# Edge-phase hidden layer of the second GNN block: duplicated mean-attribute weights and activations on two partition ranges, reordered accumulation, and the matching load and semaphore counts

A Trainium2 kernel in raw Bass, reviewed for correctness before it was run.

## The reference

~~~python
import numpy as np
import jax
import jax.numpy as jnp
def _softmax(x, axis=-1):
    return jax.nn.softmax(x, axis=axis)
def _gelu(x):
    return jax.nn.gelu(x, approximate=True)
def _silu(x):
    return jax.nn.silu(x)
def _sigmoid(x):
    return jax.nn.sigmoid(x)
def _layernorm(x, axis=-1, eps=1e-05):
    m = jnp.mean(x, axis=axis, keepdims=True)
    v = jnp.var(x, axis=axis, keepdims=True)
    return (x - m) / jnp.sqrt(v + eps)
def _scatter_add(tgt, idx, src, axis=0):
    return tgt.at[idx].add(src)
def _segment_sum(src, seg, n):
    return jax.ops.segment_sum(src, seg, n)
kernel_name = 'mk_gnn_resnorm_d4_gnn_r64_811cbc'
def setup_inputs(seed: int=0):
    np.random.seed(seed)
    _w = jnp.asarray
    def _rec_inputs():
        import jax
        import jax.numpy as jnp
        _gk = jax.random.key(seed)
        x = -0.0003713 + 1 * jax.random.normal(jax.random.fold_in(_gk, 1), (100000, 128), jnp.float32)
        src = jax.random.randint(jax.random.fold_in(_gk, 2), (50000,), 0, 100000, jnp.int32)
        dst = jax.random.randint(jax.random.fold_in(_gk, 3), (50000,), 0, 100000, jnp.int32)
        _o = jnp.argsort(dst, stable=True)
        src = src[_o]
        dst = dst[_o]
        edge_attr_48 = 5.93493e-05 + 1.00006 * jax.random.normal(jax.random.fold_in(_gk, 13), (50000, 48), jnp.float32)
        edge_weight = jax.random.uniform(jax.random.fold_in(_gk, 15), (50000,), jnp.float32, 0.0, 1)
        return (x, src, dst, edge_attr_48, edge_weight)
    x, src, dst, edge_attr_48, edge_weight = _rec_inputs()
    def _L0_gnn_setup():
        import jax, jax.numpy as jnp
        import numpy as np
        N_NODES = 100000
        N_EDGES = 50000
        IN_C = 128
        OUT_C = 128
        K = 3
        def _spmm(edge_row, edge_col, edge_vals, Z):
            msgs = edge_vals[:, None] * Z[edge_col]
            return jax.ops.segment_sum(msgs, edge_row, num_segments=N_NODES)
        key = jax.random.key(seed)
        k1, k2, k3, k4, k5, k6 = jax.random.split(key, 6)
        X = jax.random.normal(k1, (N_NODES, IN_C), dtype=jnp.float32)
        edge_row = jax.random.randint(k2, (N_EDGES,), 0, N_NODES, dtype=jnp.int32)
        edge_col = jax.random.randint(k3, (N_EDGES,), 0, N_NODES, dtype=jnp.int32)
        edge_vals = jax.random.uniform(k4, (N_EDGES,), dtype=jnp.float32)
        fan_in = (K + 1) * IN_C
        bound = 1.0 / np.sqrt(fan_in)
        W = jax.random.uniform(k5, (fan_in, OUT_C), dtype=jnp.float32, minval=-bound, maxval=bound)
        b = jax.random.uniform(k6, (OUT_C,), dtype=jnp.float32, minval=-bound, maxval=bound)
        return {'X': X, 'edge_row': edge_row, 'edge_col': edge_col, 'edge_vals': edge_vals, 'W': W, 'b': b}
    _L0_gnn_all = _L0_gnn_setup()
    _L0_gnn_in = {k: v for k, v in _L0_gnn_all.items() if k in ('W', 'b')}
    del _L0_gnn_all
    def _L1_gnn_setup():
        import jax, jax.numpy as jnp
        import numpy as np
        N, E, NODE_D, EDGE_D, GLOB_D, HID, B = (100000, 25000, 128, 48, 16, 256, 64)
        key = jax.random.key(seed)
        ks = jax.random.split(key, 9)
        x = jax.random.normal(ks[0], (N, NODE_D), dtype=jnp.float32)
        edge_index = jax.random.randint(ks[1], (2, E), 0, N, dtype=jnp.int32)
        edge_attr = jax.random.normal(ks[2], (E, EDGE_D), dtype=jnp.float32)
        u = jax.random.normal(ks[3], (B, GLOB_D), dtype=jnp.float32)
        batch = jnp.sort(jax.random.randint(ks[4], (N,), 0, B, dtype=jnp.int32))
        in_dim = NODE_D + 3 * EDGE_D + GLOB_D
        s1 = 1.0 / np.sqrt(in_dim)
        s2 = 1.0 / np.sqrt(HID)
        W1 = jax.random.uniform(ks[5], (in_dim, HID), jnp.float32, -s1, s1)
        b1 = jax.random.uniform(ks[6], (HID,), jnp.float32, -s1, s1)
        W2 = jax.random.uniform(ks[7], (HID, NODE_D), jnp.float32, -s2, s2)
        b2 = jax.random.uniform(ks[8], (NODE_D,), jnp.float32, -s2, s2)
        return {'x': x, 'edge_index': edge_index, 'edge_attr': edge_attr, 'u': u, 'batch': batch, 'W1': W1, 'b1': b1, 'W2': W2, 'b2': b2}
    _L1_gnn_all = _L1_gnn_setup()
    _L1_gnn_in = {k: v for k, v in _L1_gnn_all.items() if k in ('u', 'W1', 'b1', 'W2', 'b2')}
    del _L1_gnn_all
    def _L2_gnn_setup():
        import jax, jax.numpy as jnp
        import numpy as np
        N = 50000
        E = 12500
        D_IN = 128
        HEADS = 2
        C = 64
        key = jax.random.key(seed)
        ks = jax.random.split(key, 10)
        scale = 1.0 / np.sqrt(D_IN)
        x = jax.random.normal(ks[0], (N, D_IN), dtype=jnp.float32)
        edge_index = jax.random.randint(ks[1], (2, E), 0, N, dtype=jnp.int64)
        Wq = jax.random.normal(ks[2], (D_IN, HEADS * C), dtype=jnp.float32) * scale
        Wk = jax.random.normal(ks[3], (D_IN, HEADS * C), dtype=jnp.float32) * scale
        Wv = jax.random.normal(ks[4], (D_IN, HEADS * C), dtype=jnp.float32) * scale
        Wskip = jax.random.normal(ks[5], (D_IN, HEADS * C), dtype=jnp.float32) * scale
        bq = jnp.zeros((HEADS * C,), dtype=jnp.float32)
        bk = jnp.zeros((HEADS * C,), dtype=jnp.float32)
        bv = jnp.zeros((HEADS * C,), dtype=jnp.float32)
        bskip = jnp.zeros((HEADS * C,), dtype=jnp.float32)
        return {'x': x, 'edge_index': edge_index, 'Wq': Wq, 'bq': bq, 'Wk': Wk, 'bk': bk, 'Wv': Wv, 'bv': bv, 'Wskip': Wskip, 'bskip': bskip}
    _L2_gnn_all = _L2_gnn_setup()
    _L2_gnn_in = {k: v for k, v in _L2_gnn_all.items() if k in ('Wq', 'bq', 'Wk', 'bk', 'Wv', 'bv', 'Wskip', 'bskip')}
    del _L2_gnn_all
    def _L3_gnn_setup():
        import jax, jax.numpy as jnp
        import numpy as np
        N_NODES = 100000
        D = 128
        N_EDGES = 25000
        N_LAYERS = 3
        def _spmm(vals, rows, cols, x, n):
            gathered = vals[:, None] * x[cols]
            return jax.ops.segment_sum(gathered, rows, num_segments=n)
        key = jax.random.key(seed)
        k1, k2, k3, k4 = jax.random.split(key, 4)
        emb = jax.random.normal(k1, (N_NODES, D), dtype=jnp.float32)
        vals = jax.random.uniform(k2, (N_EDGES,), dtype=jnp.float32)
        rows = jax.random.randint(k3, (N_EDGES,), 0, N_NODES, dtype=jnp.int64 if jax.config.jax_enable_x64 else jnp.int32)
        cols = jax.random.randint(k4, (N_EDGES,), 0, N_NODES, dtype=jnp.int64 if jax.config.jax_enable_x64 else jnp.int32)
        return {'emb': emb, 'vals': vals, 'rows': rows, 'cols': cols}
    _L3_gnn_all = _L3_gnn_setup()
    _L3_gnn_in = {k: v for k, v in _L3_gnn_all.items() if k in ()}
    del _L3_gnn_all
    return {'x': x, 'src': src, 'dst': dst, 'edge_attr_48': edge_attr_48, 'edge_weight': edge_weight, 'L0_gnn_W': _L0_gnn_in['W'], 'L0_gnn_b': _L0_gnn_in['b'], 'L1_gnn_u': _L1_gnn_in['u'], 'L1_gnn_W1': _L1_gnn_in['W1'], 'L1_gnn_b1': _L1_gnn_in['b1'], 'L1_gnn_W2': _L1_gnn_in['W2'], 'L1_gnn_b2': _L1_gnn_in['b2'], 'L2_gnn_Wq': _L2_gnn_in['Wq'], 'L2_gnn_bq': _L2_gnn_in['bq'], 'L2_gnn_Wk': _L2_gnn_in['Wk'], 'L2_gnn_bk': _L2_gnn_in['bk'], 'L2_gnn_Wv': _L2_gnn_in['Wv'], 'L2_gnn_bv': _L2_gnn_in['bv'], 'L2_gnn_Wskip': _L2_gnn_in['Wskip'], 'L2_gnn_bskip': _L2_gnn_in['bskip']}
def reference(x, src, dst, edge_attr_48, edge_weight, L0_gnn_W, L0_gnn_b, L1_gnn_u, L1_gnn_W1, L1_gnn_b1, L1_gnn_W2, L1_gnn_b2, L2_gnn_Wq, L2_gnn_bq, L2_gnn_Wk, L2_gnn_bk, L2_gnn_Wv, L2_gnn_bv, L2_gnn_Wskip, L2_gnn_bskip):
    import jax
    import jax.numpy as jnp
    def _L0_gnn_ref(X, edge_row, edge_col, edge_vals, W, b):
        import jax, jax.numpy as jnp
        import numpy as np
        N_NODES = 100000
        N_EDGES = 50000
        IN_C = 128
        OUT_C = 128
        K = 3
        def _spmm(edge_row, edge_col, edge_vals, Z):
            msgs = edge_vals[:, None] * Z[edge_col]
            return jax.ops.segment_sum(msgs, edge_row, num_segments=N_NODES)
        Zs = [X]
        Z = X
        for _ in range(K):
            Z = _spmm(edge_row, edge_col, edge_vals, Z)
            Zs.append(Z)
        H = jnp.concatenate(Zs, axis=1)
        return H @ W + b
    def _L1_gnn_ref(x, edge_index, edge_attr, u, batch, W1, b1, W2, b2):
        import jax, jax.numpy as jnp
        import numpy as np
        N, E, NODE_D, EDGE_D, GLOB_D, HID, B = (100000, 25000, 128, 48, 16, 256, 64)
        col = edge_index[1]
        n = x.shape[0]
        out1 = jax.ops.segment_sum(edge_attr, col, num_segments=n)
        mx = jax.ops.segment_max(edge_attr, col, num_segments=n)
        cnt = jax.ops.segment_sum(jnp.ones((edge_attr.shape[0],), edge_attr.dtype), col, num_segments=n)
        has = (cnt > 0)[:, None]
        out2 = jnp.where(has, mx, 0.0)
        out3 = out1 / jnp.maximum(cnt, 1.0)[:, None]
        feat = jnp.concatenate([x, out1, out2, out3, u[batch]], axis=1)
        h = jax.nn.relu(feat @ W1 + b1)
        out = h @ W2 + b2
        return out + x
    def _L2_gnn_ref(x, edge_index, Wq, bq, Wk, bk, Wv, bv, Wskip, bskip):
        import jax, jax.numpy as jnp
        import numpy as np
        N = 50000
        E = 12500
        D_IN = 128
        HEADS = 2
        C = 64
        n = x.shape[0]
        src, dst = (edge_index[0], edge_index[1])
        q = (x @ Wq + bq).reshape(n, HEADS, C)
        k = (x @ Wk + bk).reshape(n, HEADS, C)
        v = (x @ Wv + bv).reshape(n, HEADS, C)
        alpha = (q[dst] * k[src]).sum(-1) * (1.0 / np.sqrt(C)).astype(np.float32)
        m = jax.ops.segment_max(alpha, dst, num_segments=n)
        a = jnp.exp(alpha - m[dst])
        denom = jax.ops.segment_sum(a, dst, num_segments=n)
        agg = jax.ops.segment_sum(a[:, :, None] * v[src], dst, num_segments=n)
        agg = agg / jnp.maximum(denom, 1e-16)[:, :, None]
        out = agg.reshape(n, HEADS * C) + (x @ Wskip + bskip)
        return out
    def _L3_gnn_ref(emb, vals, rows, cols):
        import jax, jax.numpy as jnp
        import numpy as np
        N_NODES = 100000
        D = 128
        N_EDGES = 25000
        N_LAYERS = 3
        def _spmm(vals, rows, cols, x, n):
            gathered = vals[:, None] * x[cols]
            return jax.ops.segment_sum(gathered, rows, num_segments=n)
        n = emb.shape[0]
        side = _spmm(vals, rows, cols, emb, n)
        light_out = (emb + N_LAYERS * side) / (N_LAYERS + 1)
        return light_out
    edge_index = jnp.stack([src, dst])
    batch0 = jnp.zeros((100000,), jnp.int32)
    x = _layernorm(x + _L0_gnn_ref(x, src, dst, edge_weight, L0_gnn_W, L0_gnn_b), axis=-1)
    x = _layernorm(x + _L1_gnn_ref(x, edge_index, edge_attr_48, L1_gnn_u, batch0, L1_gnn_W1, L1_gnn_b1, L1_gnn_W2, L1_gnn_b2), axis=-1)
    x = _layernorm(x + _L2_gnn_ref(x, edge_index, L2_gnn_Wq, L2_gnn_bq, L2_gnn_Wk, L2_gnn_bk, L2_gnn_Wv, L2_gnn_bv, L2_gnn_Wskip, L2_gnn_bskip), axis=-1)
    x = _layernorm(x + _L3_gnn_ref(x, edge_weight, src, dst), axis=-1)
    return x
_drawn_inputs = setup_inputs
def setup_inputs(seed=0):
    import zlib
    import numpy as np
    out = dict(_drawn_inputs(seed))
    spreads = {'L2_gnn_bq': (0.0, 0.8),
     'L2_gnn_bk': (0.0, 0.8),
     'L2_gnn_bv': (0.0, 0.1),
     'L2_gnn_bskip': (0.0, 0.1)}
    factors = {'L1_gnn_b1': 7.074, 'L1_gnn_b2': 2.897}
    for name, (base, spread) in spreads.items():
        noise = np.random.default_rng([zlib.crc32(name.encode()), seed]).standard_normal(out[name].shape)
        drawn = base * np.exp(spread * noise) if base else spread * noise
        out[name] = jnp.asarray(drawn.astype(out[name].dtype))
    for name, factor in factors.items():
        out[name] = (out[name] * factor).astype(out[name].dtype)
    return out
~~~

## The kernel before

This version passed the check below.

Parts that the change does not touch are left out, as marked.

~~~python
from contextlib import ExitStack
import concourse.bass as bass
from concourse import mybir
F32 = mybir.dt.float32
BF16 = mybir.dt.bfloat16
I32 = mybir.dt.int32
I16 = mybir.dt.int16
ALU = mybir.AluOpType
ACT = mybir.ActivationFunctionType
AX = mybir.AxisListType
P = 128
T = 4
G = T * P
SL = 4
EPS = 1e-5
VAR4 = 1.0 + EPS / 1.5625
EPS4 = EPS * EPS / 1.5625
EPS25 = EPS / 1.5625
FMAX = 3.4028234e38
BIG = 1 << 23
AM = 64
LIST = 6
QB = 15
ZR = 1024
NODES, EDGES = 100000, 50000
def gnn_kernel(nc, x_fm, x_rows, src_g, dst_g, dnext_g, src_flat, dst_flat, w_flat, attr_fm,
               W0, b0, u, W1, b1, W2, b2, Wq, bq, Wk, bk, Wv, bv, Ws, bs, out):
    N_PAD = x_rows.shape[0]
    E_PAD = -(-EDGES // (2 * G)) * 2 * G
    EG = E_PAD // G
    NI = -(-NODES // (SL * G))
    EI = -(-EG // SL)
    EC = E_PAD // P
    EB = EC // T
    TI = SL * T
    AF = attr_fm.shape[0] - AM
    AK = AM + AF
    HID = W1.shape[1]
    HC = HID // P
    UF = u.shape[1]
    N2 = -(-EI // 2)
    N0 = NI - EI - N2
    LF = P
    while E_PAD > P * LF:
        LF *= 2
    LB = LF.bit_length() - 1
    TB = LB + 7
    RP = E_PAD // LF
    LJ = LF // P
    HALF = N_PAD // 2
    EH = E_PAD // 2
    N_X = NI * SL * G
# ... lines 53 to 55 left out
    with ctx:
        def sb(name, shape, dt=F32):
            return ctx.enter_context(nc.sbuf_tensor(name, shape, dt))
        def dram(name, shape, dt=F32):
            return nc.dram_tensor(name, shape, dt, kind="Internal").ap()
        AFTER = {
# ... lines 62 to 77 left out
        BASE = {n: first_of(n)[1] for n in AFTER}
# ... lines 79 to 81 left out
        def S(name, s=""):
            key = f"{first_of(name)[0]}{s if by_slot(name) else ''}"
            if key not in sems:
                sems[key] = ctx.enter_context(nc.semaphore(key))
            return sems[key]
        ZE = [dram(f"Z{k}E", [E_PAD + ZR, P]) for k in (1, 2)]
# ... lines 88 to 90 left out
        Y = dram("Y", [N_X + E_PAD, P])
        ZT = [dram(f"Z{k}T", [P, E_PAD]) for k in (1, 2)]
        ATT = dram("ATT", [AK, E_PAD])
        MNT = dram("MNT", [AF, E_PAD])
        X2DT = dram("X2DT", [P, E_PAD])
        PAIRS = {p: dram("rows_" + "_".join(p), [2, E_PAD]) for p in (
            ("same", "samem"), ("last", "notlast"))}
        ROWS = {n: t[k:k + 1, :] for p, t in PAIRS.items() for k, n in enumerate(p)}
        ROWS["s_same"] = dram("row_s_same", [1, E_PAD])
        ROWS["inv"] = dram("row_inv", [1, E_PAD])
        PAY = dram("PAY", [E_PAD, 4], I32)
        VQ = dram("VQ", [E_PAD, 1], I32)
        SROW = dram("SROW", [1, E_PAD + 2])
        cols_d = dram("cols_d", [3, P])
        bank = [ctx.enter_context(nc.psum_tensor(f"bank{b}", [P, T, P], F32)) for b in range(8)]
# ... lines 106 to 140 left out
        def early(name, shape, dt=F32):
            return prep_ctx.enter_context(nc.sbuf_tensor(name, shape, dt))
# ... lines 143 to 195 left out
        x1, x2, x3 = ([t[:, :, :] for t in x] for x in (x1s, x2s, x3s))
        x1T = slots("x1T", [P, G])
        hT = [slots(f"hT{c}_", [P, G]) for c in range(HC)]
        t2, x2T, x4 = slots("t2", [P, T, P]), slots("x2T", [P, T, P]), slots("x4", [P, T, P])
        zin = [slots(f"zin{k}_", [P, T, P]) for k in range(3)]
# ... lines 201 to 211 left out
        def flat(t):
            return t[:, :, :].rearrange("p t f -> p (t f)")
        att, mnt, atr = ([flat(a) for a in z] for z in zin)
        x2d = fB
        xg, atr_e, att_e = x4, atr, [flat(z) for z in zE]
        xs, qT, prod, dlt, dec, elt = x1T, hT[0], hT[1], att, mnt, atr
        aw, av, den, agg, aggn, own = [flat(t) for t in xT], f2B, zT, [flat(t) for t in zE], x2T, xT
        held = [[flat(z) for z in zE], [flat(x) for x in x1s], [flat(x) for x in x2s], [x[:, :] for x in x1T],
                *[[h[:, :] for h in hs] for hs in hT], *[[flat(z) for z in zs] for zs in zin], f2B, fmB,
                [flat(x) for x in x3s], [flat(x) for x in x2T]]
        HB = len(held)
        def epos(g):
            return bass.ds(g * G, G)
        def at(eng, name, s, count):
# ... lines 226 to 240 left out
        def void(eng, i, s, *counts):
            if not isinstance(i, int) or i * SL + s < EG:
                return False
            for name, done, n in counts:
                if by_slot(name):
# ... lines 246 to 255 left out
        PIECES, RUN = 28, 8
# ... lines 257 to 266 left out
        VA = (PB0 - 1) * V0
        VB = min(len(pay_blocks) - PB0, EI * SL) * V1 + max(EI * SL - (len(pay_blocks) - PB0), 0) * V2
# ... lines 269 to 276 left out
        def two(stage):
# ... lines 278 to 280 left out
            return both
        def steps(eng, n, *stages, unrolled=False, peeled=0):
            def iteration(i):
                for s in range(SL):
# ... lines 285 to 326 left out
        def _(sp):
# ... lines 328 to 331 left out
            E_ROW = E_PAD - LF
# ... lines 333 to 339 left out
            sp.dma_start(dstc[:, :], dst_flat[1:E_PAD + 1].rearrange("(p c) -> p c", p=P)).then_inc(S("ld_prep"), 16)
            sp.dma_start(dstn[:, :], dst_flat[2:E_PAD + 2].rearrange("(p c) -> p c", p=P)).then_inc(S("ld_prep"), 16)
            for t, a in ((gdst, dst_g), (gdn, dnext_g)):
                sp.dma_start(t[:, :], a[:, 0:EC]).then_inc(S("ld_prep"), 16)
            for t, a in ((W0I[:, :, :], W0.rearrange("(k p) n -> p k n", p=P)),
                         (W1x[:, :], W1[0:P, :]),
                         (W1u[:, :], W1[P + 3 * AF:P + 3 * AF + UF, :]),
                         (ucol[:, :], u[0:1, :].rearrange("a f -> f a")),
                         (b1c[:, :], b1.rearrange("(c p) -> p c", p=P)),
                         (W2s[:, :, :], W2.rearrange("(c p) n -> p c n", p=P)),
                         (Wqs[:, :], Wq), (Wks[:, :], Wk), (Wvs[:, :], Wv), (WsI[:, :], Ws),
                         (bqc[:, :], bq.rearrange("(p a) -> p a", a=1)),
                         (bkc[:, :], bk.rearrange("(p a) -> p a", a=1)),
                         (bvc[:, :], bv.rearrange("(p a) -> p a", a=1)),
                         (brow[:, 0, :], b0.rearrange("(a p) -> a p", a=1)),
                         (brow[:, 1, :], b2.rearrange("(a p) -> a p", a=1)),
                         (brow[:, 2, :], bs.rearrange("(a p) -> a p", a=1))):
                sp.dma_start(t, a).then_inc(S("ld_const"), 16)
            sp.wait_ge(S("init_w1"), 1)
            for t, a in ((W1a[0:AF, :], W1[P:P + AF, :]),
                         (W1a[AM:AK, :], W1[P + AF:P + 2 * AF, :]),
                         (W1m[0:AF, :], W1[P + 2 * AF:P + 3 * AF, :])):
                sp.dma_start(t, a).then_inc(S("ld_const"), 16)
            sp.wait_ge(S("ends"), 1)
            for r in range(2):
                sp.dma_start(SROW[:, r * (E_PAD + 1):r * (E_PAD + 1) + 1], ends[0:1, 0:1]).then_inc(S("st_srow"), 16)
            sp.wait_ge(S("init_zero"), 1)
            for k in range(2):
                sp.dma_start(ZE[k][0:ZR, :].rearrange("(p r) f -> p r f", p=P),
                             zrows[:, :].rearrange("p (o f) -> p o f", o=1).to_broadcast([P, ZR // P, P])
                             ).then_inc(S("zeroed"), 16)
            sp.wait_ge(S("keys_sorted"), 2 * (TB - LB) + 1)
            sp.dma_start(SROW[:, 1:E_PAD + 1].rearrange("a (p f) -> (a p) f", f=LF), sold[0:RP, :]
                         ).then_inc(S("st_srow"), 16)
            sp.wait_ge(S("st_srow"), 48)
            for t, o in ((sprev, 0), (snext, 2)):
                sp.dma_start(t[0:RP, :], SROW[:, o:o + E_PAD].rearrange("a (p f) -> (a p) f", f=LF)
                             ).then_inc(S("ld_srow"), 16)
            sp.wait_ge(S("payload"), 4)
            sp.dma_start(PAY.rearrange("(p f) w -> p (f w)", f=LF),
                         payl[0:RP, :, :].rearrange("p f w -> p (f w)")).then_inc(S("st_pay"), 16)
            sp.wait_ge(S("cnt_local"), 2)
            sp.dma_start(cols_d[0:1, :].rearrange("a p -> p a"), cntl[:, EC - 1:EC]).then_inc(S("carry"), 16)
# ... lines 383 to 401 left out
            def pair_load(t, pair, g, sem):
                sp.dma_start(t[:, :, :], PAIRS[pair][:, epos(g)].rearrange("(o k) n -> o k n", o=1
                                                                           ).to_broadcast([P, 2, G])).then_inc(sem, 16)
            def row_load(t, row, g, sem, first=0, n=P):
                sp.dma_start(t[first:first + n, :], row[0:1, epos(g)].to_broadcast([n, G])).then_inc(sem, 16)
            def edge_group(i, s, rev):
                return (EG - 1 - s) - i * SL if rev else i * SL + s
# ... lines 409 to 415 left out
            def zT_store(k):
                def stage(i, s):
                    if void(sp, i, s, ("st_zT", seq(k, i), 16)):
                        return
                    ready(sp, "scanned", s, seq(k, i))
                    sp.dma_start(ZT[k][:, epos(i * SL + s)], zT[s][:, :]).then_inc(S("st_zT", s), 16)
                return stage
            def zE_store(k):
# ... lines 424 to 456 left out
            def attr_load(i, s):
# ... lines 458 to 460 left out
                reuse(sp, "st_att", s, i, 32)
                sp.dma_start(atr_e[s][0:AK, :], attr_fm[:, epos(g)]).then_inc(S("ld_attr", s), 16)
                row_load(f2B[s], ROWS["same"], g, S("ld_attr", s), 0, AF)
                row_load(fmB[s], ROWS["samem"], g, S("ld_attr", s), AM, AF)
                row_load(fmB[s], ROWS["inv"], g, S("ld_attr", s), 0, AF)
            def attr_store(i, s):
# ... lines 467 to 469 left out
                ready(sp, "attr_mean", s, i)
                sp.dma_start(ATT[:, epos(g)], att_e[s][0:AK, :]).then_inc(S("st_att", s), 16)
                sp.dma_start(MNT[:, epos(g)], atr_e[s][0:AF, :]).then_inc(S("st_att", s), 16)
            all_slots(sp, "st_zT", 2 * EI * 16)
            all_slots(sp, "st_z2", 2 * EI * 16)
            def z_load(i, s):
                if void(sp, i, s, ("ld_z", i, 32)):
                    return
                reuse(sp, "mm1", s, ci("s", i))
                for k in range(2):
                    sp.dma_start(flat(zin[k][s]), ZT[k][:, epos(i * SL + s)]).then_inc(S("ld_z", s), 16)
            def source_store(k, table, first, done, count):
                def stage(i, s):
                    if void(sp, i, s, (f"st_x{k + 1}_", [NI, 0, 0][k] + i, 16)):
                        return
                    ready(sp, done, s, count("s", i))
                    sp.dma_start(rows_at(table, first, i * SL + s), [x1, x2, x3][k][s]
                                 ).then_inc(S(f"st_x{k + 1}_", s), 16)
                return stage
            steps(sp, EI, (z_load, 0), (spmm_rows(2), 0), (attr_load, 0), (source_store(0, X1, N_X, "ln1_out", ci), 2),
                  (attr_store, 1), (source_store(1, X2, 0, "ln2_out", ci), 5),
                  (source_store(2, Y, N_X, "ln3_out", x3i), 5), peeled=1)
            all_slots(sp, "mm1", NI + EI)
            all_slots(sp, "st_att", EI * 32)
            def att_load(i, s):
                if void(sp, i, s, ("ld_att", i, 32), ("ld_last", i, 16)):
                    return
                g = edge_group(i, s, True)
                reuse(sp, "hidden", s, ci("d", i))
                sp.dma_start(att[s][0:AK, :], ATT[:, epos(g)]).then_inc(S("ld_att", s), 16)
                sp.dma_start(mnt[s][0:AF, :], MNT[:, epos(g)]).then_inc(S("ld_att", s), 16)
                reuse(sp, "x2d", s, i)
                pair_load(ffB[s], ("last", "notlast"), g, S("ld_last", s))
            def x2d_store(i, s):
                if void(sp, i, s, ("st_x2d", i, 16)):
                    return
                ready(sp, "x2d", s, i)
                sp.dma_start(X2DT[:, epos(edge_group(i, s, True))], x2d[s][:, :]).then_inc(S("st_x2d", s), 16)
            def x2_store(i, s):
                if void(sp, i, s, ("st_x2_", EI + i, 16)):
                    return
                ready(sp, "ln2_out", s, ci("d", i))
                sp.dma_start(rows_at(X2, E_PAD, edge_group(i, s, True)), x2[s]).then_inc(S("st_x2_", s), 16)
            steps(sp, EI, (att_load, 0), (x2_store, 3), (x2d_store, 5), peeled=1)
            sp.wait_ge(S("placed_v"), 16 * EC)
            all_slots(sp, "x_turned", EI)
            sp.dma_start(flat(x4[0])[0:RP, 0:LF].bitcast(I32), VQ.rearrange("(p f) a -> p (f a)", f=LF)
                         ).then_inc(S("ld_v"), 16)
            all_slots(sp, "st_x2d", 16 * EI)
            def x2d_load(i, s):
                if void(sp, i, s, ("ld_x2d", i, 32)):
                    return
                reuse(sp, "skip_e", s, i)
                reuse(sp, "decayed", s, i)
                sp.dma_start(x2d[s][:, :], X2DT[:, epos(i * SL + s)]).then_inc(S("ld_x2d", s), 16)
                row_load(fmB[s], ROWS["samem"], i * SL + s, S("ld_x2d", s))
            def x3_store(i, s):
# ... lines 527 to 542 left out
        def _(pool):
# ... lines 544 to 566 left out
            def gather(table, width, tile, index, sem):
                pool.sem_inc(S("go"), 1)
                for t in range(T):
                    pool.indirect_dma_start(
                        out=tile[:, t, 0:width], out_offset=None, in_=table,
                        in_offset=bass.IndirectOffsetOnAxis(ap=index[t], axis=0)).then_inc(sem, 16)
            def cols(table, g):
                return [table[:, g * T + t:g * T + t + 1] for t in range(T)]
            def pay_cols(word, g):
                return [pays[:, g * T + t, word:word + 1] for t in range(T)]
            def scatter(table, rows, index, sem):
                pool.sem_inc(S("go"), 1)
                for t in range(T):
                    pool.indirect_dma_start(
                        out=table, out_offset=bass.IndirectOffsetOnAxis(ap=index[t], axis=0),
                        in_=rows[t], in_offset=None,
                        bounds_check=table.shape[0] - 1, oob_is_err=False).then_inc(sem, 16)
            pool.wait_ge(S("tables"), 1)
            pool.wait_ge(S("st_pay"), 16)
# ... lines 586 to 592 left out
            def codes(first, n):
                for c in range(first, min(first + n, EC)):
                    pool.indirect_dma_start(
                        out=VQ, out_offset=bass.IndirectOffsetOnAxis(ap=s_q[:, c:c + 1], axis=0),
                        in_=s_v[:, c:c + 1], in_offset=None,
                        bounds_check=E_PAD - 1, oob_is_err=False).then_inc(S("placed_v"), 16)
            for b in range(PB0):
                if b >= 2:
# ... lines 601 to 634 left out
            def x_gather(i, s):
                if void(pool, i, s):
                    return
                reuse(pool, "x_turned", s, i)
                gather(x_rows, P, xg[s], cols(s_src, i * SL + s), S("gathered_x", s))
            steps(pool, EI, (z_gather(2), 0), (x_gather, 0), unrolled=True)
            all_slots(pool, "st_x1_", (NI + EI) * 16)
# ... lines 642 to 644 left out
            def dst_gather(i, s):
# ... lines 646 to 648 left out
                at(pool, "t2", s, ci("d", i))
                gather(X1, P, gat[s], cols(d_x1, edge_group(i, s, True)), S("gathered", s))
            VR = VA + VB
            def v_scatter(i, s):
# ... lines 653 to 663 left out
            def att_gather(i, s):
                if void(pool, i, s):
                    return
                at(pool, "turned", s, seq(3, i))
                gather(X2, P, gat[s], cols(d_v, i * SL + s), S("gathered", s))
            def out_scatter(i, s):
                if void(pool, i, s):
                    return
                ready(pool, "ln4_out", s, x4i("att", i))
                scatter(Y, [x4[s][:, t, :] for t in range(T)], cols(d_out, i * SL + s), S("scattered2", s))
            steps(pool, EI, (att_gather, 0), (out_scatter, 6), unrolled=True)
            all_slots(pool, "st_x3_", 2 * EI * 16)
# ... lines 676 to 681 left out
            def fin_scatter(i, s):
# ... lines 683 to 686 left out
                ready(pool, "ln4_out", s, x4i("fin", i))
                scatter(out, [x4[s][:, t, :] for t in range(T)], cols(s_out, i * SL + s), S("scattered", s))
            def held_scatter(i, s):
                ready(pool, "ln4_out", s, x4i("fin", i))
                scatter(out, [held[i][s][:, t * P:(t + 1) * P] for t in range(T)], cols(s_out, i * SL + s),
                        S("scattered", s))
            def later(stage):
# ... lines 694 to 703 left out
        def _(pe):
            pe.wait_ge(S("ident"), 1)
            asked = 0
            def keys_turned(dst, tile, n=P):
                for j in range(LJ):
                    mm = pe.transpose(dst[:, j, 0:n], tile[0:n, j * P:(j + 1) * P], ident[0:n, 0:n])
                mm.then_inc(S("keys_turned"), 1)
            for lv in range(LB + 1, TB + 1):
                for way, dst in enumerate((bT1, bTR)):
# ... lines 713 to 719 left out
            def pair_turned(banks, tile):
                for k, dst in enumerate(banks):
                    for j in range(LJ):
                        b = (k * LJ + j) * P
                        mm = pe.transpose(dst[:, j, :], tile[:, b:b + P], ident[:, :])
                mm.then_inc(S("keys_turned"), 1)
            sorted_by(asked + 1)
            for a, dst in ((sq_f, bT1), (sold, bTR)):
# ... lines 728 to 734 left out
            sorted_by(asked + 5)
            for k in range(8):
                mm = pe.transpose((bT1, bTR)[k // 4][0:1, k % 4, :], tot[:, k:k + 1], ident[:, :])
            mm.then_inc(S("keys_turned"), 1)
            sorted_by(asked + 6)
            for k, (row, b) in enumerate(((rowc, 0), (rowc, P), (rowm, 0), (rowm, P), (rown, 1), (rown, P + 1), (rowq, 1),
                                          (rowp, 1))):
                mm = pe.transpose(bH0[:, 0, k:k + 1], row[0:1, b:b + P], ident[0:1, 0:1])
            mm.then_inc(S("keys_turned"), 1)
            sorted_by(asked + 7)
            pair_turned((bMLP, bSK), val)
            sorted_by(asked + 8)
            pair_turned((bT1, bTR), mkey[0])
            sorted_by(asked + 9)
            keys_turned(bH0, x1i, RP)
            keys_turned(bH1, vA, RP)
            pe.wait_ge(S("tables"), 6)
            pe.wait_ge(S("W_ready"), 6 + HC)
            pe.matmul(bBK[:, 0, :], drop[:, :], WsI[:, :], start=True, stop=False, skip_group_check=True)
            pe.matmul(bBK[:, 0, :], lastrow[:, :], brow[:, 2, :], start=False, stop=True, skip_group_check=True
                      ).then_inc(S("Ws_mm"), 1)
            pe.wait_ge(S("ld_const"), 16 * 19)
            for c in range(HC):
                mm = pe.matmul(bT1[:, c, 0:1], W1u[:, c * P:(c + 1) * P], ucol[:, :], start=True, stop=True)
            mm.then_inc(S("u_part"), 1)
            pe.wait_ge(S("b1u"), 1)
            pe.wait_ge(S("W_ready"), 7 + HC)
            pe.wait_ge(S("ld_bias"), 48)
            pe.wait_ge(S("consts"), 1)
            for k, dst in enumerate((bT1, bMLP)):
                mm = pe.matmul(dst[:, :, :], ones3[:, :], bias3[:, k:k + 1, :].to_broadcast([3, T, P]),
                               start=True, stop=True, skip_group_check=True)
            mm.then_inc(S("u_part"), 1)
            def turn(dst, tiles):
                for t in range(T):
                    mm = pe.transpose(dst[:, t, :], tiles[t], ident[:, :])
                return mm
            def z_turn(k):
                def stage(i, s):
                    if void(pe, i, s, ("turned", seq(k if k < 3 else k - 1, i), 1)):
                        return
                    if k == 4:
                        at(pe, "gathered", s, moved(4, i + 1, s))
# ... lines 778 to 800 left out
            def chain_a(kind, i, s):
# ... lines 802 to 811 left out
                for t in range(T):
                    mm = pe.matmul(bT1[:, t, :], xT[s][:, t, :], W0I[:, 0, :], start=False,
                                   stop=kind == "node", skip_group_check=True)
                    if kind == "s":
                        for k in range(3):
                            z = zin[k][s][:, t, :] if k < 2 else zT[s][:, t * P:(t + 1) * P]
                            mm = pe.matmul(bT1[:, t, :], z, W0I[:, k + 1, :], start=False,
                                           stop=k == 2, skip_group_check=True)
                mm.then_inc(S("mm1", s), 1)
            def bias(bank_, k):
                pe.matmul(bank_[:, :, :], ones3[:, :], bias3[:, k:k + 1, :].to_broadcast([3, T, P]),
                          start=True, stop=False, skip_group_check=True)
            def chain_b1(kind, i, s):
                c = ci(kind, i)
                if kind != "node" and void(pe, i, s, ("x1_turned", c, 1)):
                    return
                if kind == "d":
                    at(pe, "gathered", s, moved(3, i + 1, s))
                    prior(pe, "x1T", s, c)
                    turn(bIN, [gat[s][:, t, 0:P] for t in range(T)]).then_inc(S("x1_turned", s), 1)
                else:
                    ready(pe, "ln1_out", s, c)
                    turn_shared(c, s, 3, "x2T")
                    turn(bTR, [x1[s][:, t, :] for t in range(T)]).then_inc(S("x1_turned", s), 1)
            def turn_shared(c, s, back, name):
                d = (s - back) // SL
                at(pe, name, (s - back) % SL, c + d + 1)
            def chain_b2(kind, i, s):
                c = ci(kind, i)
                if kind != "node" and void(pe, i, s, ("hidden", c, 1)):
                    return
                ready(pe, "x1T", s, c)
                prior(pe, "relu", s, c)
                if kind == "d":
                    ready(pe, "ld_att", s, i, 32)
                for h in range(HC):
                    cols = slice(h * P, (h + 1) * P)
                    mm = pe.matmul(bH[h][:, :, :], W1x[:, cols], x1T[s][:, :], start=True, stop=kind != "d")
                    if kind == "d":
                        pe.matmul(bH[h][:, :, :], W1a[0:AK, cols], att[s][0:AK, :], start=False, stop=False)
                        mm = pe.matmul(bH[h][:, :, :], W1m[0:AF, cols], mnt[s][0:AF, :], start=False, stop=True)
                mm.then_inc(S("hidden", s), 1)
            def chain_c(kind, i, s):
                c = ci(kind, i)
                if kind != "node" and void(pe, i, s, ("mlp", c, 1)):
                    return
                ready(pe, "relu", s, c)
                ready(pe, "seeded_c", s, c)
                for t in range(T):
                    for h in range(HC):
                        mm = pe.matmul(bMLP[:, t, :], hT[h][s][:, t * P:(t + 1) * P], W2s[:, h, :], start=False,
                                       stop=h == HC - 1, skip_group_check=True)
                mm.then_inc(S("mlp", s), 1)
                ready(pe, "mlp", s, c)
            def chain_d1(kind, i, s):
                c = ci(kind, i)
                if kind != "node" and void(pe, i, s, ("x2_turned", c, 1)):
                    return
                ready(pe, "ln2_out", s, c)
                if kind == "d":
                    prior(pe, "x2sel", s, i)
                else:
# ... lines 874 to 876 left out
                    if isinstance(i, int) and i * SL + s + 2 >= end * SL:
                        at(pe, "x1T", SL - 1, c - i + end)
                    else:
                        at(pe, "x1T", (s + 2) % SL, c + ahead + 1)
                turn(bTR, [x2[s][:, t, :] for t in range(T)]).then_inc(S("x2_turned", s), 1)
            def chain_d2(kind, i, s):
# ... lines 883 to 893 left out
            def skip(lhs, dst, sem, ones_row=True):
# ... lines 895 to 897 left out
                for t in range(T):
                    mm = pe.matmul(dst[:, t, :], lhs[0:n, t, :], WsI[0:n, :], start=ones_row, stop=True,
                                   skip_group_check=True)
                mm.then_inc(sem, 1)
            def of(kind, stage, first=0):
                return lambda i, s: stage(kind, i + first, s)
# ... lines 904 to 931 left out
            for j in range(LJ):
                mm = pe.transpose(bSK[:, j, 0:RP], flat(x4[1])[0:RP, j * P:(j + 1) * P], ident[0:RP, 0:RP])
            mm.then_inc(S("v_turned"), 1)
            pe.wait_ge(S("d_v"), 1)
            all_slots(pe, "x1T", NI + 2 * EI)
            def att_q(i, s):
                if void(pe, i, s, ("q_mm", i, 1)):
# ... lines 939 to 959 left out
            def att_base(i, s):
                if void(pe, i, s, ("skip_e", i, 1)):
                    return
                prior(pe, "t3", s, i)
                skip(x2d[s][:, :].rearrange("p (t f) -> p t f", t=T), bBK, S("skip_e", s), False)
            def att_back(i, s):
                if void(pe, i, s, ("agg_turned", i, 1)):
# ... lines 967 to 970 left out
                for t in range(T):
                    mm = pe.matmul(bH1[:, 0, 2 * t:2 * t + 2], den[s][:, t * P:(t + 1) * P], hsel[:, :],
                                   start=True, stop=True, skip_group_check=True)
                mm.then_inc(S("agg_turned", s), 1)
            steps(pe, EI, (z_turn(4), 0), (att_q, 0), (att_alpha, 1), (att_v, 2), (att_base, 3), (att_k, 0),
                  (att_back, 3), peeled=1)
# ... lines 977 to 980 left out
        def _(act):
            act.wait_ge(S("u_part"), 1)
            for c in range(HC):
                a = act.activation(b1u[:, c:c + 1], bT1[:, c, 0:1], ACT.Identity, bias=b1c[:, c:c + 1])
            a.then_inc(S("b1u"), 1)
# ... lines 986 to 1058 left out
            def x1_out(kind, first=0):
                def stage(i, s):
                    c = ci(kind, i + first)
                    if kind != "node" and void(act, i, s, ("x1T", c, 1)):
                        return
                    ready(act, "x1_turned", s, c)
                    reuse(act, "hidden", s, c)
                    evac(x1T[s][:, :], flat(bIN if kind == "d" else bTR), S("x1T", s))
                return stage
            def relu(kind, first=0):
                def stage(i, s):
# ... lines 1070 to 1073 left out
                    reuse(act, "mlp", s, c)
                    for h in range(HC):
                        a = act.activation(hT[h][s][:, :], flat(bH[h]), ACT.Relu, bias=b1u[:, h:h + 1])
                    a.then_inc(S("relu", s), 1)
# ... lines 1078 to 1145 left out
        def _(dve):
            dve.memset(W1a[:, :], 0.0)
            dve.memset(W1m[:, :], 0.0).then_inc(S("init_w1"), 1)
            dve.memset(zrow[:, :], 0.0)
            dve.memset(zrows[:, :], 0.0).then_inc(S("init_zero"), 1)
# ... lines 1151 to 1158 left out
            C = P // 2
# ... lines 1160 to 1198 left out
            dve.drain()
            def halves(t, h, flip=False):
                w = t.rearrange("p (x two l) -> p x two l", two=2, l=h)
                return w[:, :, 0, :], w[:, :, 1, ::-1] if flip else w[:, :, 1, :]
            at_key = 0
            t_bank, a_bank, h_bank = (flat(b)[:, 0:LF] for b in (bT1, bTR, bH0))
            def order_step(src, h, flip=False, mark=None):
                nonlocal at_key
                dst = key[1 - at_key][:, :]
# ... lines 1208 to 1306 left out
            NS = P * LF
            TOP = float(1 << 21)
# ... lines 1309 to 1388 left out
            for k in range(2):
                w = slice(k * LF, (k + 1) * LF)
                dve.tensor_tensor_scan(cnt_s[:, w], ones2[:, 0:LF], is_s[:, w], 0.0, ALU.mult, ALU.add)
                dve.tensor_tensor_scan(last_d[:, w], high2[:, 0:LF], key_d[:, w], -8.0, ALU.min, ALU.max)
# ... lines 1393 to 1425 left out
            for k in range(2):
                w = slice(k * LF, (k + 1) * LF)
                dve.tensor_scalar(cnt_s[:, w], cnt_s[:, w], car[:, k:k + 1], None, ALU.add)
                dve.tensor_scalar(last_d[:, w], last_d[:, w], car[:, 2 + k:3 + k], None, ALU.max)
# ... lines 1430 to 1494 left out
            dve.drain()
            dve.tensor_scalar(samem[:, :], same[:, :], 0.5, FMAX, ALU.subtract, ALU.mult).then_inc(S("prep"), 1)
            dve.wait_ge(S("prep"), 2)
            dve.tensor_scalar(samem[:, :], samem[:, :], 2.0, None, ALU.mult).then_inc(S("flags"), 1)
            dve.scalar_tensor_tensor(out=d_out[:, :], in0=geq[:, :], scalar=float(BIG), in1=d_x1[:, :],
                                     op0=ALU.mult, op1=ALU.add).then_inc(S("tables"), 1)
            dve.tensor_tensor_scan(cntl[:, :], same[:, :], onesE[:, :], 0.0, ALU.mult, ALU.add
                                   ).then_inc(S("cnt_local"), 1)
            dve.drain()
            dve.memset(ctmp[:, :], 0.0)
            dve.drain()
            dve.tensor_tensor_scan(allsame[:, :], same[:, :], ctmp[:, :], 1.0, ALU.mult, ALU.add
                                   ).then_inc(S("cnt_local"), 1)
            dve.wait_ge(S("carry_row"), 16)
            dve.tensor_tensor_scan(crow[:, 2, :], crow[:, 1, :], crow[:, 0, :], 0.0, ALU.mult, ALU.add
                                   ).then_inc(S("carry_scan"), 1)
            dve.wait_ge(S("carry_col"), 16)
            dve.scalar_tensor_tensor(out=ctmp[:, :], in0=allsame[:, :], scalar=ccol[:, 0:1], in1=cntl[:, :],
                                     op0=ALU.mult, op1=ALU.add).then_inc(S("prep"), 1)
            dve.wait_ge(S("prep"), 3)
            dve.reciprocal(inv[:, :], ctmp[:, :]).then_inc(S("inv"), 1)
            dve.wait_ge(S("ld_const"), 16 * 19)
            dve.wait_ge(S("ident"), 1)
            dve.tensor_tensor(W0I[:, 0, :], W0I[:, 0, :], ident[:, :], ALU.add)
            dve.tensor_tensor(WsI[:, :], WsI[:, :], ident[:, :], ALU.add)
            dve.drain()
            centred_w = [W0I[:, k, :] for k in range(4)] + [W2s[:, c, :] for c in range(HC)] + [WsI[:, :]]
            for k, w in enumerate(centred_w):
                dve.bn_stats(wmean[:, k, 0:6], w)
            dve.drain()
            for k in range(len(centred_w)):
                dve.bn_aggr(wmean[:, k, 6:8], wmean[:, k, 0:6])
            dve.drain()
            for k, w in enumerate(centred_w):
                dve.tensor_scalar(w, w, wmean[:, k, 6:7], None, ALU.subtract).then_inc(S("W_ready"), 1)
            for k in range(3):
                dve.bn_stats(wmean[0:1, k, 0:6], brow[:, k, :])
            dve.drain()
            for k in range(3):
                dve.bn_aggr(wmean[0:1, k, 6:8], wmean[0:1, k, 0:6])
            dve.drain()
            for k in range(3):
                dve.tensor_scalar(brow[:, k, :], brow[:, k, :], wmean[0:1, k, 6:7], None, ALU.subtract)
# ... lines 1538 to 1628 left out
            def layer2(kind, first=0):
                def stage(i, s):
# ... lines 1631 to 1634 left out
                    reuse(dve, "squared1", s, c)
                    rows = gat[s][:, :, 0:P] if kind == "d" else x1[s]
                    dve.scalar_tensor_tensor(out=t2[s][:, :, :], in0=rows, scalar=2.0, in1=bMLP[:, :, :],
                                             op0=ALU.mult, op1=ALU.add).then_inc(S("t2", s), 1)
                return stage
# ... lines 1640 to 1663 left out
            def attr_scan(i, s):
# ... lines 1665 to 1669 left out
                dve.tensor_tensor_scan(att_e[s][0:AF, :], f2B[s][0:AF, :], atr_e[s][0:AF, :],
                                       att_e[s - 1][0:AF, G - 1:G], ALU.mult, ALU.add)
                dve.tensor_tensor_scan(att_e[s][AM:AK, :], fmB[s][AM:AK, :], atr_e[s][AM:AK, :],
                                       att_e[s - 1][AM:AK, G - 1:G], ALU.min, ALU.max).then_inc(S("attr_sums", s), 1)
            def attr_mean(i, s):
                if void(dve, i, s, ("attr_mean", i, 1)):
# ... lines 1676 to 1686 left out
            def x2_select(i, s):
                if void(dve, i, s, ("x2sel", i, 1)):
                    return
                ready(dve, "x2_turned", s, ci("d", i))
                ready(dve, "ld_last", s, i, 16)
                dve.tensor_tensor(zT[s][:, :], flat(bTR), f2B[s][:, :], ALU.mult).then_inc(S("x2sel", s), 1)
            def x2_carry(i, s):
# ... lines 1694 to 1743 left out
            def att_out(i, s):
# ... lines 1745 to 1751 left out
                C = P // 2
# ... lines 1753 to 1820 left out
def kernel(**inputs):
# ... lines 1822 to 1825 left out
    N, D = a["x"].shape
    E = a["src"].shape[0]
    N_PAD = -(-(N + 1) // (2 * SL * G)) * 2 * SL * G
    E_PAD = -(-E // (SL * G)) * SL * G
    if N_PAD != 2 * E_PAD:
        N_PAD = max(N_PAD, 2 * E_PAD)
        E_PAD = N_PAD // 2
# ... lines 1833 to 1841 left out
    AF = a["edge_attr_48"].shape[1]
# ... lines 1843 to 1860 left out
    args = [nc.dram_tensor("in_" + n, v.shape, mybir.dt.from_np(v.dtype), kind="ExternalInput").ap()
            for n, v in arrays.items()]
    out = nc.dram_tensor("out_rows", (N_PAD, D), F32, kind="ExternalOutput").ap()
# ... lines 1864 to 1867 left out
~~~

## The change

In the "d" trips the mean-attribute term contracts over only 48 rows, so each of its two matmuls leaves most of the PE array idle. The change keeps a second copy of `W1m` and of `mnt` at partitions 64 to 111. Hidden half 0 uses the low rows and half 1 the high rows, so the two short matmuls sit next to each other on different row groups and in different PSUM banks and can overlap. They open the two accumulation groups, `W1x` now closes them, and the DMA counts rise from 19 to 20 and from 32 to 48.

~~~diff
--- before.py
+++ after.py
@@ -357,9 +357,10 @@
                 sp.dma_start(t, a).then_inc(S("ld_const"), 16)
             sp.wait_ge(S("init_w1"), 1)
             for t, a in ((W1a[0:AF, :], W1[P:P + AF, :]),
                          (W1a[AM:AK, :], W1[P + AF:P + 2 * AF, :]),
-                         (W1m[0:AF, :], W1[P + 2 * AF:P + 3 * AF, :])):
+                         (W1m[0:AF, :], W1[P + 2 * AF:P + 3 * AF, :]),
+                         (W1m[AM:AK, :], W1[P + 2 * AF:P + 3 * AF, :])):
                 sp.dma_start(t, a).then_inc(S("ld_const"), 16)
             sp.wait_ge(S("ends"), 1)
             for r in range(2):
                 sp.dma_start(SROW[:, r * (E_PAD + 1):r * (E_PAD + 1) + 1], ends[0:1, 0:1]).then_inc(S("st_srow"), 16)
@@ -491,14 +492,15 @@
                   (source_store(2, Y, N_X, "ln3_out", x3i), 5), peeled=1)
             all_slots(sp, "mm1", NI + EI)
             all_slots(sp, "st_att", EI * 32)
             def att_load(i, s):
-                if void(sp, i, s, ("ld_att", i, 32), ("ld_last", i, 16)):
+                if void(sp, i, s, ("ld_att", i, 48), ("ld_last", i, 16)):
                     return
                 g = edge_group(i, s, True)
                 reuse(sp, "hidden", s, ci("d", i))
                 sp.dma_start(att[s][0:AK, :], ATT[:, epos(g)]).then_inc(S("ld_att", s), 16)
-                sp.dma_start(mnt[s][0:AF, :], MNT[:, epos(g)]).then_inc(S("ld_att", s), 16)
+                for first in (0, AM):
+                    sp.dma_start(mnt[s][first:first + AF, :], MNT[:, epos(g)]).then_inc(S("ld_att", s), 16)
                 reuse(sp, "x2d", s, i)
                 pair_load(ffB[s], ("last", "notlast"), g, S("ld_last", s))
             def x2d_store(i, s):
                 if void(sp, i, s, ("st_x2d", i, 16)):
@@ -752,9 +754,9 @@
             pe.wait_ge(S("W_ready"), 6 + HC)
             pe.matmul(bBK[:, 0, :], drop[:, :], WsI[:, :], start=True, stop=False, skip_group_check=True)
             pe.matmul(bBK[:, 0, :], lastrow[:, :], brow[:, 2, :], start=False, stop=True, skip_group_check=True
                       ).then_inc(S("Ws_mm"), 1)
-            pe.wait_ge(S("ld_const"), 16 * 19)
+            pe.wait_ge(S("ld_const"), 16 * 20)
             for c in range(HC):
                 mm = pe.matmul(bT1[:, c, 0:1], W1u[:, c * P:(c + 1) * P], ucol[:, :], start=True, stop=True)
             mm.then_inc(S("u_part"), 1)
             pe.wait_ge(S("b1u"), 1)
@@ -842,15 +844,18 @@
                     return
                 ready(pe, "x1T", s, c)
                 prior(pe, "relu", s, c)
                 if kind == "d":
-                    ready(pe, "ld_att", s, i, 32)
+                    ready(pe, "ld_att", s, i, 48)
+                    for h in range(HC):
+                        rows = slice(h * AM, h * AM + AF)
+                        pe.matmul(bH[h][:, :, :], W1m[rows, h * P:(h + 1) * P], mnt[s][rows, :], start=True,
+                                  stop=False)
                 for h in range(HC):
                     cols = slice(h * P, (h + 1) * P)
-                    mm = pe.matmul(bH[h][:, :, :], W1x[:, cols], x1T[s][:, :], start=True, stop=kind != "d")
                     if kind == "d":
                         pe.matmul(bH[h][:, :, :], W1a[0:AK, cols], att[s][0:AK, :], start=False, stop=False)
-                        mm = pe.matmul(bH[h][:, :, :], W1m[0:AF, cols], mnt[s][0:AF, :], start=False, stop=True)
+                    mm = pe.matmul(bH[h][:, :, :], W1x[:, cols], x1T[s][:, :], start=kind != "d", stop=True)
                 mm.then_inc(S("hidden", s), 1)
             def chain_c(kind, i, s):
                 c = ci(kind, i)
                 if kind != "node" and void(pe, i, s, ("mlp", c, 1)):
@@ -1512,9 +1517,9 @@
             dve.scalar_tensor_tensor(out=ctmp[:, :], in0=allsame[:, :], scalar=ccol[:, 0:1], in1=cntl[:, :],
                                      op0=ALU.mult, op1=ALU.add).then_inc(S("prep"), 1)
             dve.wait_ge(S("prep"), 3)
             dve.reciprocal(inv[:, :], ctmp[:, :]).then_inc(S("inv"), 1)
-            dve.wait_ge(S("ld_const"), 16 * 19)
+            dve.wait_ge(S("ld_const"), 16 * 20)
             dve.wait_ge(S("ident"), 1)
             dve.tensor_tensor(W0I[:, 0, :], W0I[:, 0, :], ident[:, :], ALU.add)
             dve.tensor_tensor(WsI[:, :], WsI[:, :], ident[:, :], ALU.add)
             dve.drain()
~~~

## The check

The check is the build for the chip, then a run in the instruction-level simulator with its race detector on. The run must end, and the outputs must be finite and agree with the reference within bounds. The ways it can end:

A. it passes
B. a data race: two accesses to the same memory (SBUF, PSUM or DRAM) that nothing orders, a PSUM bank conflict among them
C. a semaphore race: a wait that different increments can meet, or an increment or clear that is not ordered with a wait and can change what the wait sees
D. deadlock or hang: instructions wait on each other for ever, whether the build finds the cycle, the simulator stops, or the run times out
E. NaN or inf turns up in an output or on the way
F. wrong values: finite, but they differ from the reference by more than the check allows
G. a read of memory that was never written or still holds another tile's data, or an access out of bounds
H. the build refuses the kernel: no space, an operand or instruction that the hardware rules do not allow, or a check of the builder such as low-precision accumulation
I. the chip stops the program with an error

## The review, before the run

**Constant-load count.** The first list holds 16 DMAs and the second now holds 4, so `ld_const` ends at 320. Both visible waits, on PE and DVE, read `16 * 20`. The new copy sits behind `sp.wait_ge(S("init_w1"), 1)`. That follows `dve.memset(W1m[:, :], 0.0)`, so memset and load are ordered on the new rows too.

**Per-trip load count.** `att_load` issues one ATT load and two MNT loads, 48 per slot and trip. PE waits `ready(pe, "ld_att", s, i, 48)` and the void path also adds 48. E_PAD is 50176, EG 98 and EI 25, so only slots 2 and 3 of trip 24 are void. PE returns early there as well. The next trip's loads wait on `reuse(sp, "hidden", s, ci("d", i))`, so increments of two trips cannot mix on one slot.

**Reuse of `mnt`.** It aliases `zin[1]`, which has 128 partitions, so rows 64:112 exist. Its former contents, the Z loads, were last read by `mm1`. `all_slots(sp, "mm1", NI + EI)` stands before the phase. Inside the phase `hidden` guards every row, because it is attached to the last matmul and PE completes in order. The later alias `dec` is ordered through PE and `hidden`, just as rows 0:48 were before. `all_slots(sp, "st_att", EI * 32)` orders the MNT stores before both reads; that count concerns stores and rightly stays.

**PSUM groups.** HC is 2, so the slices are 0:48 and 64:112. For "d", each bank gets `W1m` (start), then `W1a`, then `W1x` with `start=False` and `stop=True`. For the other kinds `W1x` has both start and stop. The opening matmul writes all 128 partitions and 512 columns of its bank. The two open groups lie in separate banks `bH[0]` and `bH[1]`, so neither start clears the other's written bits. `prior(pe, "relu", s, c)` precedes every write.

**Row tiling.** Both operands of each short matmul start at the same partition, 0 or 64, which are legal row-tile starts. 48 rows fit in a 64-row tile. The Trainium skill's TensorE page says matmuls of different row groups may overlap but start and end in program order. Its PSUM page forbids different row tiles from hitting one bank together; here the banks differ. The `W1a` (112 rows) and `W1x` (128 rows) matmuls that follow use row groups overlapping both tiles.

**Uninitialised data.** Rows 48:64 of `mnt` are never read by the new slices. `W1m` is loaded on every row read.

**Shapes.** The allocation of `W1m` is not in the excerpt. It is always sliced `0:AF` and is memset whole, while exact-size tiles such as `W1u` use `:`. That suggests more than 48 rows. If it had only 48, the build would refuse `W1m[AM:AK, :]`.

**Numerics.** The same three products are summed in fp32 in another order, so the difference is rounding only. The second weight copy holds the same rows of W1, and the column slice `h * P:(h + 1) * P` matches its bank.

**Least trusted place.** Semaphores are chained between phases through `AFTER` and `BASE`, whose entries are not shown and are not changed. If some later name took over the `ld_att` semaphore with a base of `EI * 32`, its base would be 25 × 16 = 400 too low. Its waits would then pass early, giving a data or semaphore race. The same holds for any hidden wait on `ld_att` or `ld_const` with the old number. Every visible use was updated consistently, and a successor chained onto `ld_att` is only a possibility. It lowers confidence without being a finding.

**Deadlock.** The extra DMA adds no wait, and all visible raised waits have matching increments.

Chances: A 0.74, B 0.07, C 0.07, D 0.01, E 0.01, F 0.03, G 0.02, H 0.04, I 0.01.

Forecast: A.

## The result

The version passed the check. It also gave the right result on a Trainium2 chip.

## Which parts matter

Each of these was run through the same check:

- the change without its part at lines 500 to 500 (from `sp.dma_start(mnt[s][0:AF, :], MNT[:, epos(g)]).then_inc(S("ld_att", s)`) of the kernel before: deadlocked ("DeadlockException: Deadlock detected! / simulate(): machine quiescent with 29 timeline(s) still parked — deadlock: /   core 0 I-10208: parked on SemWait { wait: SyncWait { sync_type: semaphore, id: 205, ant_name: Some("t2"), wait_mode: sem_ge_imm, wait_value: Some(297), wait_reg: None }, receive_overhead_ns: 8 }")
- the change without its part at lines 756 to 756 (from `pe.wait_ge(S("ld_const"), 16 * 19)`) of the kernel before: passed the check
- the change without its part at lines 846 to 852 (from `ready(pe, "ld_att", s, i, 32)`) of the kernel before: failed with a semaphore race ("SemaphoreRace: PE (I-21450) waits for semaphore $173 ld_att0 >= 32, which can be met by SP (I-2064) (incremented it to 16), SP (I-2065) (incremented it to 32) and also by SP (I-2065) (incremented it to 32), SP (I-2066) (incremented it to 48): on hardware the wait may pass after either.")

## Why

**Per-trip loads.** `att_load` issues one ATT load and two `mnt` loads on `ld_att`, 3 × 16 = 48. PE waits `ready(pe, "ld_att", s, i, 48)`, so it passes only when all three have landed.

Two runs fix this number from both sides. With the part at lines 846 to 852 left out, PE waited for 32 while SP brought the semaphore to 16, 32 and 48. The tool reported a semaphore race on `ld_att0`: the loads with the second and third increments could meet the wait as well as the first and second. By the order of issue these are the two `mnt` loads, so the wait could pass while the ATT load, which the `W1a` matmul reads, is still in flight.

With the part at line 500 left out, each trip makes 32. On SP, a trip's loads come first and the next trip's `reuse(sp, "hidden", s, ci("d", i))` stands before the next loads of that slot. On PE, the wait for 48 stands before the matmul that increments `hidden`. So PE waits for an increment that only SP's next loads could bring, and SP waits ahead of them, in `x2_store` of slot 0, for `ln2_out`, which follows from `hidden` of that stopped PE trip. The run ended in a deadlock. The one parked line printed is a wait on `t2`, further along the chain; it does not name this pair.

**Void slots.** EG is 98 and EI is 25, so slots 2 and 3 of trip 24 load nothing. The `void` count was raised to 48 with the rest. Leaving it at 32 was not run.

**Constants.** The lists hold 16 + 4 DMAs, and 20 × 16 = 320. The run with PE's wait left at `16 * 19` passed. The likely reason is order: PE first executes `pe.wait_ge(S("W_ready"), 6 + HC)`, which is 8. DVE makes seven of those increments in the `centred_w` loop, after its own `dve.wait_ge(S("ld_const"), 16 * 20)`. Unless eight increments come from elsewhere in left-out lines, reaching 8 means that DVE has already seen 320. PE's own wait then adds nothing. DVE's wait looks like the one that carries the order; lowering it was not run.

**Reuse of `mnt`.** Inside the phase, the next trip's loads overwrite rows 64:112 only after `hidden`. That increment is on the last matmul of the stage, now the `W1x` of the second half, and PE completes matmuls in order. Attaching it to the first half's `W1x`, for example, could let ACT's `relu` read `bH[1]` while the second half's matmuls still write it; that was not run.

**Accumulation.** In "d" trips `W1m` opens each bank with `start=True`, `W1a` adds, and `W1x` closes with `start=kind != "d"`, that is False. A fixed `start=True` on `W1x` would clear the bits and overwrite the two earlier terms (not run). The halves use separate banks `bH[0]` and `bH[1]`, so one start does not touch the other group.

**Second copy.** The matmul for half 1 reads rows 64:112 of `W1m` and `mnt`, and both are loaded there. Leaving out the second weight load was not run.

**Not settled.** No run separates the new matmul order from the wait in lines 846 to 852, since that run stopped at the wait. No timing is shown, so the gain from the overlap is open. The allocations and the semaphore helpers are left out above; the pass shows only that they accept this use.

## On a chip

The Trainium skill's TensorE page says matmuls in different row groups may overlap, and its PSUM page says different row tiles writing one bank and quadrant at once raise a collision, so the overlap of the two opening matmuls is a point for the chip. In the code they write different banks, and the run on a Trainium2 chip gave the right result. That was one reported result; how far the matmuls overlapped there is not shown.

## The review in hindsight

The forecast of A was right. The deciding step was the count "48 per slot and trip. PE waits `ready(pe, "ld_att", s, i, 48)`", joined to the `hidden` reuse wait that keeps two trips from mixing. The two failing left-out runs show that this was the count to check: a lower wait races and a missing load deadlocks.

Its inference that `W1m` has more than 48 rows was borne out, since the build accepted `W1m[AM:AK, :]`.

The least trusted place was a possible successor of `ld_att` in `AFTER` with an outdated base. The name `ld_att0` in the race message shows that `ld_att` is the first name on its semaphore; the pass shows no stale base that the check could see.

A small gap: the constant-load paragraph treats the PE and DVE waits alike. PE's `W_ready` wait a few lines above most likely already follows DVE's wait for 320, and the run with PE's old number passed. This did not affect the forecast.

## What to carry to other kernels

When a change adds a DMA to a counted semaphore, recount the increments per trip and compare them with the wait: too low a wait can be met by the wrong DMAs, and too high a wait can deadlock against the reuse of the slot. For each wait that must change, look whether an earlier wait on the same engine already implies it; one updated count here was not needed for the check to pass. When short matmuls are placed on different row groups so that they overlap, give them different PSUM banks, since the Trainium skill's PSUM page says that two row tiles writing one bank and quadrant at the same time is an error.
